# A change to a kernel

A Trainium2 kernel in Tile. Each change is traced through the code before it is run; then its result is given, and at the end why.

## The inputs

From the reference program:

~~~python
kernel_name = 'mk_gnn_resnorm_d2_gnn_r8_73d3f7'
~~~

The reference program's inputs, by name, type and shape:

~~~text
x: float32 [6250, 128]
src: int32 [106250]
dst: int32 [106250]
edge_type_40: int32 [106250]
edge_weight: float32 [106250]
L0_gnn_rFeatures: float32 [40, 128]
L0_gnn_relation_weights: float32 [40, 128, 128]
L0_gnn_loop_weight: float32 [128, 128]
L1_gnn_W1: float32 [128, 128]
L1_gnn_W2: float32 [128, 128]
L1_gnn_b1: float32 [1, 128]
L1_gnn_b2: float32 [1, 128]
~~~

## The kernel

This version passes the check below. Parts that the changes do not touch are left out, as marked.

~~~python
import math
from contextlib import ExitStack
import concourse.bass as bass
from concourse import mybir
F32 = mybir.dt.float32
F16 = mybir.dt.float16
I32 = mybir.dt.int32
AF = mybir.ActivationFunctionType
ALU = mybir.AluOpType
AX = mybir.AxisListType
PSUM = bass.MemoryType.PSUM
DRAM = bass.MemoryType.DRAM
P = 128
N, E, D, R = 6250, 106250, 128, 40
NT = 49
CH = 831
J = 11
BL = 11
PB = 22
MARGIN = 42
EPS = 1e-5
GS = 4
SX, SW = 2.0 ** 4, 2.0 ** 8
SA0 = 2.0 ** -2
SX1, SEW = 2.0 ** 12, 2.0 ** 8
NG = 15
GC = 32
CP = NG * GC
TX = NT + 4
GW = 256
SG = 2.0 ** 6
SLOTS = 4
RAW = 24
PERM = 0.27
NEG = 7
def span_tiles(c0, c1, reach):
    lo = (c0 * P * N) // E - MARGIN
    hi = -((-c1 * P * N) // E) + reach + MARGIN
    return max(0, lo // P), min(NT - 1, hi // P)
def blocks(first):
    return [(c, min(c + BL, CH) - c) + span_tiles(c, min(c + BL, CH) - 1, J) for c in range(first, CH, BL)]
B0 = blocks(0)
B1 = blocks(CP)
B2 = []
for g_ in range(NG):
    lo_ = (g_ * GC * P * N) // E - MARGIN
    for h_ in range(2):
        B2.append((max(0, (lo_ + h_ * P) // P), min(NT - 1, (lo_ + 2 * MARGIN + h_ * P + P - 1) // P)))
def touching(spans):
    return [[b for b, (lo, hi) in enumerate(spans) if lo <= t <= hi] for t in range(NT)]
TB = [touching(x) for x in ([b[2:] for b in B0], [b[2:] for b in B1], B2)]
OWN = [max(0, min(NT - 4, ((g * GC * P * N) // E - 30) // P)) for g in range(NG)]
def emit(tc, a, out, force=False):
    nc = tc.nc
    with ExitStack() as ctx:
        bad = ctx.enter_context(tc.tile_pool(name="bad", bufs=1)).tile([1, 1], I32, name="bad")
        with ExitStack() as fast:
            fast_path(fast, nc, tc, a, out, bad)
        if force:
            nc.vector.memset(bad, 1)
        v = nc.values_load(bad[0:1, 0:1], min_val=0, max_val=1)
        with tc.If(v > 0):
            with ExitStack() as gen:
                general_path(gen, nc, tc, a, out)
def general_path(ctx, nc, tc, a, out):
    pool = lambda name, bufs, **k: ctx.enter_context(tc.tile_pool(name=name, bufs=bufs, **k))
    cst, wk = pool("gcst", 1), pool("gwk", 1)
    dr = pool("gdr", 1, space=DRAM)
    ps = pool("gps", 1, space=PSUM)
    V, S, PE, G, SP = nc.vector, nc.scalar, nc.tensor, nc.gpsimd, nc.sync
    RW = D + 4
    rows = NT * P + P
    agg = dr.tile([rows, RW], F32, name="gagg")
    lap = dr.tile([rows, RW], F32, name="glap")
    x1 = dr.tile([NT * P, D], F32, name="gx1")
    eye, wr, iloop = (cst.tile(s, F32, name=n) for n, s in (("geye", [P, P]), ("gwr", [P, R, D]), ("giloop", [P, P])))
    w1, w2, b1, b2 = (cst.tile([P, P], F32, name=n) for n in ("gw1", "gw2", "gb1", "gb2"))
    iot = cst.tile([P, R], F32, name="giot")
    spare, tri, zero = (cst.tile(s, F32, name=n) for n, s in (("gspare", [P, 1]), ("gtri", [P, P]), ("gzero", [P, RW])))
    SP.dma_start(eye, a["eye"])
    SP.dma_start(wr, a["wrel"])
    SP.dma_start(iloop, a["loop"])
    SP.dma_start(w1, a["W1"])
    SP.dma_start(w2, a["W2"])
# ... lines 85 to 88 left out
    SP.dma_start(tri, a["tri"])
    V.tensor_tensor(out=iloop, in0=iloop, in1=eye, op=ALU.add)
    V.tensor_tensor(out=b1, in0=b1, in1=b2, op=ALU.add)
    V.memset(zero, 0.0)
# ... lines 93 to 95 left out
    def rsqrt(v):
        s, t = wk.tile([P, 1], F32, name="grs"), wk.tile([P, 1], F32, name="grt")
        S.activation(s, v, AF.Sqrt)
        V.reciprocal(s, s)
        V.tensor_tensor(out=t, in0=s, in1=s, op=ALU.mult)
        V.tensor_tensor(out=t, in0=t, in1=v, op=ALU.mult)
        V.tensor_scalar(t, t, -0.5, 1.5, op0=ALU.mult, op1=ALU.add)
        V.tensor_tensor(out=s, in0=s, in1=t, op=ALU.mult)
        return s
    def layer_norm(y):
        st, mv = wk.tile([P, 6], F32, name="gst"), wk.tile([P, 2], F32, name="gmv")
        V.bn_stats(st, y)
        V.bn_aggr(mv, st)
        ve = wk.tile([P, 1], F32, name="gve")
        V.tensor_scalar(ve, mv[:, 1:2], EPS, None, op0=ALU.add)
        r = rsqrt(ve)
        V.tensor_scalar(y, y, mv[:, 0:1], r[:, 0:1], op0=ALU.subtract, op1=ALU.mult)
    def flip(v, name):
        p = ps.tile([P, P], F32, name="gflip")
        PE.transpose(p, v, eye)
        o = wk.tile([P, P], F32, name=name)
        V.tensor_copy(o, p)
        return o
    def row_gather(name, table, idx, width):
        h = wk.tile([P, width], F32, name=name)
        G.indirect_dma_start(out=h, out_offset=None, in_=table,
                             in_offset=bass.IndirectOffsetOnAxis(ap=idx[:, 0:1], axis=0))
        return h
    def edges(layer):
        sums = lap if layer else agg
        with tc.For_i(0, CH, 1) as c:
            si, di, ti = (wk.tile([P, 1], I32, name=n) for n in ("gsi", "gdi", "gti"))
            for o, k in ((si, "srcT"), (di, "dstT"), (ti, "typT")):
                SP.dma_start(o, a[k][:, bass.ds(c, 1)])
            m = wk.tile([P, RW], F32, name="gm")
            V.memset(m, 0.0)
            h = row_gather("gh", x1 if layer else a["x"], si, D)
            if layer:
                w = wk.tile([P, 1], F32, name="gw")
                SP.dma_start(w, a["ewT"][:, bass.ds(c, 1)])
                V.tensor_scalar(m[:, 0:D], h, w[:, 0:1], None, op0=ALU.mult)
            else:
                tf = wk.tile([P, 1], F32, name="gtf")
                V.tensor_copy(tf, ti)
                V.tensor_scalar(m[:, D:D + 1], tf, R - 0.5, None, op0=ALU.is_lt)
                tm, tmi = wk.tile([P, 1], F32, name="gtm"), wk.tile([P, 1], I32, name="gtmi")
# ... lines 142 to 145 left out
                mask = wk.tile([P, R], F32, name="gmask")
                V.tensor_scalar(mask, iot, tf[:, 0:1], None, op0=ALU.is_equal)
                hT = flip(h, "ghT")
                for r in range(R):
                    p = ps.tile([P, P], F32, name="gmsg", bufs=2)
                    PE.matmul(p, hT, wr[:, r, :], start=True, stop=True)
                    V.scalar_tensor_tensor(m[:, 0:D], p, mask[:, r:r + 1], m[:, 0:D], op0=ALU.mult, op1=ALU.add)
            df = wk.tile([P, 1], F32, name="gdf")
            V.tensor_copy(df, di)
            dT = flip(df.to_broadcast([P, P]), "gdT")
            same = wk.tile([P, P], F32, name="gsame")
            V.tensor_scalar(same, dT, df[:, 0:1], None, op0=ALU.is_equal)
            p = ps.tile([P, RW], F32, name="gsum")
            PE.matmul(p, same, m, start=True, stop=True)
            old = row_gather("gold", sums, di, RW)
            V.tensor_tensor(out=old, in0=old, in1=p, op=ALU.add)
            before, nb = wk.tile([P, P], F32, name="gbefore"), wk.tile([P, 1], F32, name="gnb")
            V.tensor_tensor(out=before, in0=same, in1=tri, op=ALU.mult)
            V.tensor_reduce(nb, before, axis=AX.X, op=ALU.max)
            to, toi = wk.tile([P, 1], F32, name="gto"), wk.tile([P, 1], I32, name="gtoi")
# ... lines 166 to 170 left out
    def load(name, table, t, width):
        o = wk.tile([P, width], F32, name=name)
        SP.dma_start(o, table[bass.ds(t * P, P), :])
        return o
    edges(0)
    with tc.For_i(0, NT, 1) as t:
        g, y = load("gg", agg, t, RW), load("gy", a["x"], t, D)
        gT = flip(g[:, 0:D], "ggT")
        z = ps.tile([P, P], F32, name="gz")
        PE.matmul(z, gT, iloop, start=True, stop=True)
        dg = wk.tile([P, 1], F32, name="gdg")
        V.tensor_scalar(dg, g[:, D:D + 1], 1.0, None, op0=ALU.max)
        r = rsqrt(dg)
        hh = wk.tile([P, P], F32, name="ghh")
        S.activation(hh, z, AF.Relu, scale=r[:, 0:1])
        V.tensor_tensor(out=y, in0=y, in1=hh, op=ALU.add)
        layer_norm(y)
        SP.dma_start(x1[bass.ds(t * P, P), :], y)
    edges(1)
    with tc.For_i(0, NT, 1) as t:
        g, y = load("gg", lap, t, RW), load("gy", x1, t, D)
        gT, yT = flip(g[:, 0:D], "ggT"), flip(y, "gyT")
        aa, bb = wk.tile([P, P], F32, name="gaa"), wk.tile([P, P], F32, name="gbb")
        V.tensor_tensor(out=aa, in0=gT, in1=yT, op=ALU.add)
        V.tensor_tensor(out=bb, in0=gT, in1=yT, op=ALU.mult)
        z = ps.tile([P, P], F32, name="gz")
        PE.matmul(z, aa, w1, start=True, stop=False)
        PE.matmul(z, bb, w2, start=False, stop=True)
        o, ss, sq = (wk.tile(s, F32, name=n) for n, s in (("go", [P, P]), ("gss", [P, 1]), ("gsq", [P, P])))
        V.tensor_tensor(out=o, in0=z, in1=b1, op=ALU.add)
        V.scalar_tensor_tensor(o, o, 0.2, o, op0=ALU.mult, op1=ALU.max)
        S.activation(sq, o, AF.Square, accum_out=ss)
        V.tensor_scalar(ss, ss, 1e-24, None, op0=ALU.max)
        r = rsqrt(ss)
        V.scalar_tensor_tensor(y, o, r[:, 0:1], y, op0=ALU.mult, op1=ALU.add)
        layer_norm(y)
        SP.dma_start(out[bass.ds(t * P, P), :], y)
def fast_path(ctx, nc, tc, a, out, bad):
    V, S, PE, G, SP = nc.vector, nc.scalar, nc.tensor, nc.gpsimd, nc.sync
    def pools(stack):
        return lambda name, bufs, **k: stack.enter_context(tc.tile_pool(name=name, bufs=bufs, **k))
    pool = pools(ctx)
    cst = pool("cst", 1)
    dr = pool("dr", 1, space=DRAM)
    psS = pool("psS", 3, space=PSUM)
    psT = pool("psT", 1, space=PSUM)
    psC = pool("psC", 1, space=PSUM)
    psM = pool("psM", 2, space=PSUM)
    psZ = pool("psZ", 1, space=PSUM)
    table0 = dr.tile([NT * P, 2 * D], F16, name="table0")
    table1 = dr.tile([NT * P, 2 * D], F16, name="table1")
    x1d = dr.tile([NT * P, D], F32, name="x1d")
    slots = dr.tile([NG, TX * P], F16, name="slots")
    def tiles_of(t, n):
        return slice(t * P, (t + n) * P)
    srcT = cst.tile([P, CH], I32, name="srcT")
    key = cst.tile([P, CH], F32, name="key")
    rel = cst.tile([P, CH], F16, name="rel")
    ewh = cst.tile([P, CH], F16, name="ewh")
    ewl = cst.tile([P, CH], F16, name="ewl")
    io16 = cst.tile([P, R * J], F16, name="io16")
    eye = cst.tile([P, P], F32, name="eye")
    ey16 = cst.tile([P, P], F16, name="ey16")
    pid = cst.tile([P, 1], F32, name="pid")
    ones = cst.tile([P, 1], F32, name="ones")
    w1 = cst.tile([P, P], F32, name="w1")
    w2 = cst.tile([P, P], F32, name="w2")
    bias = cst.tile([P, P], F32, name="bias")
    ioj = cst.tile([P, J, PB], F16, name="ioj")
    io4 = cst.tile([P, GW, 4], F16, name="io4")
    nr = [cst.tile([rows, NT, SLOTS], F16, name=f"nr{i}") for i, rows in enumerate((BL * J, BL * J, P))]
    dsr = cst.tile([P, NG, 56], F16, name="dsr")
    wsl = cst.tile([P, NG, TX], F32, name="wsl")
    ok = cst.tile([P, 8], F32, name="ok")
# ... lines 245 to 247 left out
    whi = c0.tile([P, R, D], F16, name="whi")
    wlo = c0.tile([P, R, D], F16, name="wlo")
    rfh = c0.tile([R, D], F16, name="rfh")
    rfl = c0.tile([R, D], F16, name="rfl")
    iloop = c0.tile([P, P], F32, name="iloop")
    typ = c0.tile([P, CH], F16, name="typ")
    st16 = c0.tile([P, CP], F16, name="st16")
    sl16 = c0.tile([P, CP], F16, name="sl16")
    dg16 = c0.tile([P, CP], F16, name="dg16")
    rank = c0.tile([P, CP], F16, name="rank")
    ior = c0.tile([P, R, PB], F16, name="ior")
    iot = c0.tile([P, TX, GC], F16, name="iot")
    iok = c0.tile([P, P, GC // 2], F16, name="iok")
    seg = c0.tile([P, TX, GC], F16, name="seg")
    tri = c0.tile([P, P], F16, name="tri")
    ones40 = c0.tile([R, 1], F16, name="ones40")
    degp = c0.tile([BL * J, len(B0)], F16, name="degp")
    nid0 = c0.tile([BL * J, len(B0)], F32, name="nid0")
    nid1 = c0.tile([BL * J, len(B1)], F32, name="nid1")
    nid2 = c0.tile([P, 2 * NG], F32, name="nid2")
    neg = c0.tile([P, P], F16, name="neg")
    mxw = c0.tile([P, 4], F32, name="mxw")
    mxx = c0.tile([P, 13], F32, name="mxx")
# ... lines 271 to 274 left out
    def gather(table, c, raw=False):
        h = hp.tile([P, D] if raw else [P, 2 * D], F32 if raw else F16, name=f"h{c}", tag="h")
        G.indirect_dma_start(out=h, out_offset=None, in_=table,
                             in_offset=bass.IndirectOffsetOnAxis(ap=srcT[:, c:c + 1], axis=0))
        return h
    start = ExitStack()
    st = pools(start)("st", 2)
    dstT = st.tile([P, CH], I32, name="dstT", bufs=1)
    typT = st.tile([P, CH], I32, name="typT", bufs=1)
    dfi = st.tile([P, CH], I32, name="dfi", tag="tmp")
    dgi = st.tile([P, NG], I32, name="dgi", bufs=1)
# ... lines 286 to 288 left out
    SP.dma_start(dfi, a["dfirst"].to_broadcast([P, CH]))
    S.dma_start(dgi, a["gfirst"].to_broadcast([P, NG]))
    PF = 5
    hs = {c: gather(a["x"], c, True) for c in range(PF)}
    XP = 5
    PIECES = [(t, min(NT, t + XP)) for t in range(0, NT, XP)]
    def const(o, name):
        rows, n = o.shape[0], math.prod(o.shape[1:])
        f = o if len(o.shape) == 2 else o.rearrange("p a b -> p (a b)")
        for q in range(0, n, 512):
            m = min(512, n - q)
            t = st.tile([P, 512], F32, name=f"k_{name}{q}", tag="k")
            v = a[name][:, q:q + m]
            SP.dma_start(t[:rows, :m], v if v.shape[0] == rows else v.to_broadcast([rows, m]))
            S.activation(f[:, q:q + m], t[:rows, :m], AF.Copy)
    const(io16, "iota")
    relf = st.tile([P, CH], F32, name="relf", tag="tmp")
    V.tensor_tensor(out=relf, in0=dstT, in1=dfi, op=ALU.subtract)
    V.scalar_tensor_tensor(key, typT, float(J), relf, op0=ALU.mult, op1=ALU.add)
    V.tensor_copy(rel, relf)
    V.tensor_copy(typ, typT)
    for t0, t1 in PIECES:
        n = t1 - t0
        xp = st.tile([P, XP, D], F32, name=f"xs{t0}", tag="xs")
        stg = st.tile([P, XP, 2 * D], F16, name=f"stg{t0}", tag="stg")
        SP.dma_start(xp[:, :n, :], a["x"][t0 * P:t1 * P, :].rearrange("(t p) d -> p t d", p=P))
        S.activation(stg[:, :n, 0:D], xp[:, :n, :], AF.Copy, scale=SX)
        V.scalar_tensor_tensor(stg[:, :n, D:2 * D], xp[:, :n, :], SX, stg[:, :n, 0:D],
                               op0=ALU.mult, op1=ALU.subtract)
        SP.dma_start(table0[t0 * P:t1 * P, :].rearrange("(t p) d -> p t d", p=P), stg[:, :n, :])
# ... lines 319 to 325 left out
    for q in range(8):
        sl = slice(q * 5, q * 5 + 5)
        wr[q] = st.tile([P, 5, D], F32, name=f"wr{q}", tag="wr")
        SP.dma_start(wr[q], a["wrel"][:, sl, :])
        S.activation(whi[:, sl, :], wr[q], AF.Copy, scale=SW)
        V.scalar_tensor_tensor(wlo[:, sl, :], wr[q], SW, whi[:, sl, :], op0=ALU.mult, op1=ALU.subtract)
    rf = st.tile([R, D], F32, name="rf", bufs=1)
    bias2 = st.tile([P, P], F32, name="bias2", bufs=1)
    SP.dma_start(rf, a["rF"])
    SP.dma_start(iloop, a["loop"])
    SP.dma_start(w1, a["W1"])
    SP.dma_start(w2, a["W2"])
    SP.dma_start(bias, a["b1"].to_broadcast([P, D]))
    SP.dma_start(bias2, a["b2"].to_broadcast([P, D]))
    ew = st.tile([P, CH], F32, name="ew", tag="tmp")
# ... lines 341 to 343 left out
    V.memset(ok, 1.0)
    S.activation(rfh, rf, AF.Copy, scale=SX * SW)
    V.scalar_tensor_tensor(rfl, rf, SX * SW, rfh, op0=ALU.mult, op1=ALU.subtract)
    V.tensor_tensor(out=iloop, in0=iloop, in1=eye, op=ALU.add)
    V.tensor_tensor(out=bias, in0=bias, in1=bias2, op=ALU.add)
    S.activation(ewh, ew, AF.Copy, scale=SEW)
    V.scalar_tensor_tensor(ewl, ew, SEW, ewh, op0=ALU.mult, op1=ALU.subtract)
    for nid, name in ((nid0, "n0"), (nid1, "n1"), (nid2, "n2")):
        rows, n = nid.shape
        ni = st.tile([P, 80], I32, name=f"i_{name}", tag="ni")
        of = st.tile([P, 1], F32, name=f"o_{name}", tag="no")
# ... lines 355 to 363 left out
    for i, v in enumerate(nr):
        rows = v.shape[0]
        ni = st.tile([P, NT * SLOTS], I32, name=f"ni{i}", tag="nri")
        of = st.tile([P, NT * SLOTS], F32, name=f"of{i}", tag="nro")
        SP.dma_start(ni[:rows], a[f"nr{i}"])
        SP.dma_start(of[:rows], a[f"no{i}"])
        V.tensor_tensor(out=v.rearrange("p t s -> p (t s)"), in0=ni[:rows], in1=of[:rows], op=ALU.add)
# ... lines 371 to 375 left out
    sh = st.tile([P, CP], I32, name="sh", tag="tmp")
    V.tensor_scalar(sh, srcT[:, 0:CP], 7, None, op0=ALU.arith_shift_right)
    V.tensor_copy(st16, sh)
    sa = st.tile([P, CP], I32, name="sa", tag="tmp")
    V.tensor_scalar(sa, srcT[:, 0:CP], P - 1, None, op0=ALU.bitwise_and)
    V.tensor_copy(sl16, sa)
    V.tensor_tensor(out=dg16.rearrange("p (g k) -> p g k", k=GC),
                    in0=dstT[:, 0:CP].rearrange("p (g k) -> p g k", k=GC),
                    in1=dgi[:, :, None].to_broadcast([P, NG, GC]), op=ALU.subtract)
    start.close()
    gp0 = pool0("gp0", 2)
    pm = pool0("pm", 1)
    def hold(wk, col, rows, v, op, cmp, bound, absolute=False):
        m = wk.tile([P, 1], F32, name="hold", tag="hold")
        V.tensor_reduce(m[:rows], v, axis=AX.X, op=op, apply_absolute_value=absolute)
        V.scalar_tensor_tensor(ok[:rows, col:col + 1], m[:rows], bound, ok[:rows, col:col + 1], op0=cmp, op1=ALU.mult)
    def check_nodes(nid, name, col):
        rows, n = nid.shape
        lim = wk0.tile([P, 2 * len(B0)], F32, name=f"lim_{name}", tag="lim", bufs=1)
        t, u = (wk0.tile([P, len(B0)], F32, name=f"{x}_{name}", tag=x, bufs=1) for x in ("nlo", "nhi"))
        SP.dma_start(lim[:rows, :2 * n], a[name].to_broadcast([rows, 2 * n]))
        V.tensor_tensor(out=t[:rows, :n], in0=nid, in1=lim[:rows, 0:n], op=ALU.is_ge)
        V.tensor_tensor(out=u[:rows, :n], in0=nid, in1=lim[:rows, n:2 * n], op=ALU.is_le)
        V.tensor_tensor(out=t[:rows, :n], in0=t[:rows, :n], in1=u[:rows, :n], op=ALU.mult)
        hold(wk0, col, rows, t[:rows, :n], ALU.min, ALU.is_ge, 0.5)
    def check_w(q):
        V.tensor_reduce(mxw[:, q:q + 1], whi[:, q * 10:q * 10 + 10, :], axis=AX.XY, op=ALU.max,
                        apply_absolute_value=True)
    def check_rank():
        lim, t = (wk0.tile([P, CP], F16, name=x, tag=x, bufs=1) for x in ("rlim", "rt"))
        lim_f = wk0.tile([P, CP], F32, name="lim_f", bufs=1)
        SP.dma_start(lim_f, a["own"].to_broadcast([P, CP]))
        V.tensor_tensor(out=lim, in0=st16, in1=lim_f, op=ALU.subtract)
        V.tensor_scalar(t, lim, 3.0, None, op0=ALU.is_le)
        V.scalar_tensor_tensor(t, lim, 0.0, t, op0=ALU.is_ge, op1=ALU.mult)
        V.tensor_scalar(t, t, float(P), float(P), op0=ALU.mult, op1=ALU.add)
        V.tensor_tensor(out=t, in0=t, in1=rank, op=ALU.is_ge)
        hold(wk0, 6, P, t, ALU.min, ALU.is_ge, 0.5)
# ... lines 414 to 416 left out
    checks[54] = lambda: check_nodes(nid0, "lim0", 2)
    checks[58] = lambda: hold(wk0, 3, P, ewh, ALU.max, ALU.is_le, 1.25 * SEW, True)
    checks[62] = lambda: hold(wk0, 3, R, rfh, ALU.max, ALU.is_le, 12.0 * SX * SW, True)
    checks[66] = lambda: hold(wk0, 4, P, mxw, ALU.max, ALU.is_le, SW)
    checks[70] = lambda: hold(wk0, 4, P, mxw, ALU.max, ALU.is_ge, SW / 128)
    checks[74] = lambda: check_nodes(nid1, "lim1", 2)
    checks[78] = lambda: check_nodes(nid2, "lim2", 2)
    checks[82] = lambda: hold(wk0, 7, P, dg16, ALU.min, ALU.is_ge, 0.0)
    checks[86] = lambda: hold(wk0, 7, P, dg16, ALU.max, ALU.is_le, GW - 1.0)
    def verdict(wk):
        p = psM.tile([1, 8], F32, name="pok", tag="m")
        PE.matmul(p, ones, ok, start=True, stop=True)
        t, u = (wk.tile([1, 1], F32, name=n) for n in ("nok", "nbad"))
        V.tensor_reduce(t, p, axis=AX.X, op=ALU.add)
        V.tensor_scalar(u, t, 8.0 * P - 0.5, None, op0=ALU.is_lt)
        V.tensor_copy(bad, u)
    def batch(first, b):
        return list(range(first + b * PB, min(CH, first + (b + 1) * PB)))
    def rsqrt(wk, v, r, n, tag):
        s = wk.tile([P, GS], F32, name=f"{tag}_s", tag=f"{tag}_s")[:, :n]
        t = wk.tile([P, GS], F32, name=f"{tag}_t", tag=f"{tag}_t")[:, :n]
        S.activation(s, v, AF.Sqrt)
        V.reciprocal(s, s)
        V.tensor_tensor(out=t, in0=s, in1=s, op=ALU.mult)
        V.tensor_tensor(out=t, in0=t, in1=v, op=ALU.mult)
        V.tensor_scalar(t, t, -0.5, 1.5, op0=ALU.mult, op1=ALU.add)
        V.tensor_tensor(out=r, in0=s, in1=t, op=ALU.mult)
    def norm_gen(wk, y, n, o, tag):
        st = wk.tile([P, GS, 6], F32, name=f"st_{tag}", tag="st")
        mv = wk.tile([P, GS, 2], F32, name=f"mv_{tag}", tag="mv")
        ve = wk.tile([P, GS], F32, name=f"ve_{tag}", tag="ve")
        rs = wk.tile([P, GS], F32, name=f"rs_{tag}", tag="rs")
        for k in range(n):
            V.bn_stats(st[:, k, :], y[:, k, :])
        for k in range(n):
            V.bn_aggr(mv[:, k, :], st[:, k, :])
        V.tensor_scalar(ve[:, :n], mv[:, :n, 1], EPS, None, op0=ALU.add)
        yield
        rsqrt(wk, ve[:, :n], rs[:, :n], n, "nn")
        V.scalar_tensor_tensor(ve[:, :n], mv[:, :n, 0], -1.0, rs[:, :n], op0=ALU.mult, op1=ALU.mult)
        yield
        for k in range(n):
            S.activation(o[:, k, :], y[:, k, :], AF.Identity, bias=ve[:, k:k + 1], scale=rs[:, k:k + 1])
    class Sums:
        def __init__(self, wk, oh, layer, kinds):
            self.wk, self.oh, self.layer, self.kinds, self.at = wk, oh, layer, kinds, {}
            self.of = [[(f, b) for f in kinds for b in TB[f][t]] for t in range(NT)]
        def ready(self, t):
            return all(k in self.at for k in self.of[t])
        def put(self, keys, T, scale, tag):
            n = max(c + m for _, c, m in keys)
            ah = self.wk.tile([P, GW], F16, name=f"ah{tag}", tag="ah")
            al = self.wk.tile([P, GW], F16, name=f"al{tag}", tag="al")
            S.activation(ah[:, :n], T[:, :n], AF.Copy, scale=scale)
            V.scalar_tensor_tensor(al[:, :n], T[:, :n], scale, ah[:, :n], op0=ALU.mult, op1=ALU.subtract)
            yield
            for k, c, m in keys:
                tp = psM.tile([P, 2 * P], F16, name=f"tp{tag}_{c}", tag="m")
                PE.transpose(tp[:m, 0:P], ah[:, c:c + m], ey16)
                PE.transpose(tp[:m, P:2 * P], al[:, c:c + m], ey16)
                yield
                t = self.wk.tile([P, 2 * P], F16, name=f"at{tag}_{c}", tag="at", bufs=12 if self.layer else 10)
                S.activation(t[:m], tp[:m], AF.Copy)
                self.at[k] = (t, m)
                yield
        def node_tile(self, t, deg):
            ohs = {}
            for f in self.kinds:
                bs, rows = TB[f][t], nr[f].shape[0]
                if not bs:
                    continue
                m = max(self.at[f, b][1] for b in bs)
                o = self.oh.tile([P, P, SLOTS], F16, name=f"noh{self.layer}_{t}_{f}", tag="noh", bufs=3)
                V.tensor_tensor(out=o[:m], in0=nr[f][:m, t, None, :].to_broadcast([m, P, SLOTS]),
                                in1=io4[:m, 0:P, :], op=ALU.is_equal)
                for i, b in enumerate(bs):
                    m = self.at[f, b][1]
                    ohs[f, b] = o[:m, :, i]
            yield
            ps = psM.tile([P, P], F32, name=f"ag{self.layer}_{t}", tag="m")
            ks = self.of[t]
            for k in ks:
                w, m = self.at[k]
                PE.matmul(ps, w[:m, 0:P], ohs[k], start=k == ks[0], stop=False)
                PE.matmul(ps, w[:m, P:2 * P], ohs[k], start=False, stop=k == ks[-1])
            dg = None
            if deg is not None:
                dg = psM.tile([P, 1], F32, name=f"dg{t}", tag="m")
                for k in ks:
                    m = self.at[k][1]
                    PE.matmul(dg, ohs[k], deg[:m, k[1]:k[1] + 1], start=k == ks[0], stop=k == ks[-1])
            yield
            return ps, dg
    def node_onehot(wk, cs, tag):
        n = len(cs)
        joh = wk.tile([P, J, PB], F16, name=f"joh{tag}", tag="joh")
        V.tensor_tensor(out=joh[:, :, :n], in0=rel[:, None, cs[0]:cs[0] + n].to_broadcast([P, J, n]),
                        in1=ioj[:, :, :n], op=ALU.is_equal)
        return joh
    class Streams:
        def __init__(self, n):
            self.q = [[] for _ in range(n)]
        def step(self, which=None):
            for i, q in enumerate(self.q):
                if q and (which is None or i in which):
                    try:
                        next(q[0])
                    except StopIteration:
                        q.pop(0)
        def drain(self):
            while any(self.q):
                self.step()
    groups0 = [list(range(g, min(NT, g + GS))) for g in range(0, NT, GS)]
    open0 = {}
    sums0 = Sums(wk0, op, 0, (0,))
    def tile0_gen(t):
        g, i = divmod(t, GS)
        ts = groups0[g]
        n = len(ts)
        if i == 0:
            open0[g] = (psZ.tile([P, GS, P], F32, name=f"z{g}", tag="z"),
                        wk0.tile([P, GS], F32, name=f"dc{g}", tag="dc"),
                        gp0.tile([P, GS, P], F32, name=f"xg{g}", tag="xg"))
            SP.dma_start(open0[g][2][:, :n, :], a["x"][tiles_of(t, n), :].rearrange("(t p) d -> p t d", p=P))
        z, dc, xg = open0[g]
        ps, dg = yield from sums0.node_tile(t, degp)
        ag = wk0.tile([P, P], F32, name=f"agT{t}", tag="agT")
        S.activation(ag, ps, AF.Copy, scale=1.0 / SA0)
        V.tensor_copy(dc[:, i:i + 1], dg)
        yield
        PE.matmul(z[:, i, :], ag, iloop, start=True, stop=True)
        if t != ts[-1]:
            return
        nm = wk0.tile([P, GS], F32, name=f"nm{g}", tag="nm")
        V.tensor_scalar(dc[:, :n], dc[:, :n], 1.0, None, op0=ALU.max)
        rsqrt(wk0, dc[:, :n], nm[:, :n], n, "n0")
        yield
        h = gp0.tile([P, GS, P], F32, name=f"hh{g}", tag="hh")
        for k in range(n):
            S.activation(h[:, k, :], z[:, k, :], AF.Relu, scale=nm[:, k:k + 1])
        yield
        V.tensor_tensor(out=h[:, :n, :], in0=h[:, :n, :], in1=xg[:, :n, :], op=ALU.add)
        V.tensor_reduce(mxx[:, g:g + 1], xg[:, :n, :], axis=AX.XY, op=ALU.max, apply_absolute_value=True)
        yield
        yield from norm_gen(wk0, h, n, h, f"a{g}")
        yield
        sg = gp0.tile([P, GS, 2 * D], F16, name=f"sg{g}", tag="sg")
        S.activation(sg[:, :n, 0:D], h[:, :n, :], AF.Copy, scale=SX1)
        SP.dma_start(x1d[tiles_of(ts[0], n), :].rearrange("(t p) d -> p t d", p=P), h[:, :n, :])
        yield
        V.scalar_tensor_tensor(sg[:, :n, D:], h[:, :n, :], SX1, sg[:, :n, 0:D], op0=ALU.mult, op1=ALU.subtract)
        SP.dma_start(table1[tiles_of(ts[0], n), :].rearrange("(t p) d -> p t d", p=P), sg[:, :n, :])
    def bucket_gen(g):
        gs = slice(g * GC, (g + 1) * GC)
        own = OWN[g]
        bc = lambda v, n, w: v[:, None, :].to_broadcast([P, n, w])
        ot = pm.tile([P, TX, GC], F16, name=f"ot{g}", tag="ot")
        yield 0.95
        V.tensor_tensor(out=ot, in0=bc(st16[:, gs], TX, GC), in1=iot, op=ALU.is_equal)
        yield 0.0
        base = psM.tile([P, NT], F32, name=f"base{g}", tag="m")
        for k in range(GC):
            PE.matmul(base, tri, ot[:, 0:NT, k], start=k == 0, stop=k == GC - 1)
        yield 0.2
        V.tensor_tensor(out=ot[:, 0:NT, 0], in0=ot[:, 0:NT, 0], in1=base, op=ALU.add)
        pre = pm.tile([P, TX, GC], F16, name=f"pre{g}", tag="pre")
# ... lines 583 to 587 left out
        V.tensor_tensor(out=ot[:, 0:NT, 0], in0=st16[:, g * GC:g * GC + 1].to_broadcast([P, NT]),
                        in1=iot[:, 0:NT, 0], op=ALU.is_equal)
        yield 0.95
        V.tensor_tensor(out=pre, in0=pre, in1=ot, op=ALU.mult)
# ... lines 592 to 597 left out
        ov, no, rk = (pm.tile([P, GC], F16, name=f"{x}{g}", tag=x) for x in ("ov", "no", "rk"))
# ... lines 599 to 601 left out
        V.tensor_tensor(out=ot[:, NT:TX, :], in0=ot[:, own:own + 4, :], in1=bc(ov, 4, GC), op=ALU.mult)
        V.tensor_tensor(out=ot[:, own:own + 4, :], in0=ot[:, own:own + 4, :], in1=bc(no, 4, GC), op=ALU.mult)
        rr = []
        for q in range(2):
            yield 1.15
            r = pm.tile([P, P, GC // 2], F16, name=f"rr{g}_{q}", tag=f"rr{q}")
            V.tensor_tensor(out=r, in0=bc(rk[:, q * GC // 2:(q + 1) * GC // 2], P, GC // 2), in1=iok, op=ALU.is_equal)
            rr.append(r)
        pp = psM.tile([P, 4, TX], F32, name=f"pp{g}", tag="m")
        for q, pair in enumerate(((sl16, dg16), (ewh, ewl))):
            pay = pm.tile([P, 2, TX, GC], F16, name=f"pay{g}_{q}", tag="pay")
# ... lines 613 to 620 left out
        sf, wf = (pm.tile([P, TX], F32, name=f"{x}{g}", tag=x) for x in ("sf", "wf"))
        S.activation(sf, pp[:, 0, :], AF.Copy)
        S.activation(dsr[:, g, 0:TX], pp[:, 1, :], AF.Copy)
        S.activation(wf, pp[:, 2, :], AF.Copy, scale=SG / (SX1 * SEW))
        V.scalar_tensor_tensor(wsl[:, g, :], pp[:, 3, :], SG / (SX1 * SEW), wf, op0=ALU.mult, op1=ALU.add)
        yield 0.0
        tp = psM.tile([TX, P], F32, name=f"slt{g}", tag="m")
        PE.transpose(tp, sf, eye)
        yield 0.0
        sb = pm.tile([TX, P], F16, name=f"sb{g}", tag="sb")
# ... lines 631 to 633 left out
    def onehot(c):
        ohs[c] = op.tile([P, R * J], F16, name=f"oh{c}", tag="oh")
        V.tensor_scalar(ohs[c], io16, key[:, c:c + 1], None, op0=ALU.is_equal)
    def batch_start0(b):
        cs = batch(0, b)
        n = len(cs)
        toh = wk0.tile([P, R, PB], F16, name=f"toh{b}", tag="toh")
        V.tensor_tensor(out=toh[:, :, :n], in0=typ[:, None, cs[0]:cs[0] + n].to_broadcast([P, R, n]),
                        in1=ior[:, :, :n], op=ALU.is_equal)
        cur[b] = dict(toh=toh, joh=node_onehot(wk0, cs, f"0_{b}"),
                      cnt=psC.tile([R, PB * J], F32, name=f"cnt{b}", tag="cnt"),
                      hi=sp.tile([P, PB, R * J], F16, name=f"shi{b}", tag="shi"),
                      lo=sp.tile([P, PB, R * J], F16, name=f"slo{b}", tag="slo"))
    def chunk0(b, k, c, h):
        d = cur[b]
        if c < RAW:
            x = h
            h = hp.tile([P, 2 * D], F16, name=f"hh{c}", tag="h")
            S.activation(h[:, 0:D], x, AF.Copy, scale=SX)
            V.scalar_tensor_tensor(h[:, D:], x, SX, h[:, 0:D], op0=ALU.mult, op1=ALU.subtract)
        if c + 2 < CH:
            onehot(c + 2)
        oh = ohs.pop(c)
        ps = psS.tile([P, R * J], F32, name=f"s{c}", tag="s")
        PE.matmul(ps, h[:, 0:D], oh, start=True, stop=False)
        PE.matmul(ps, h[:, D:], oh, start=False, stop=True)
        PE.matmul(d["cnt"][:, k * J:(k + 1) * J], d["toh"][:, :, k], d["joh"][:, :, k], start=True, stop=True)
        S.activation(d["hi"][:, k, :], ps, AF.Copy)
        if c % NEG == NEG - 1:
            PE.matmul(ps, neg, d["hi"][:, k, :], start=False, stop=True, skip_group_check=True)
            S.activation(d["lo"][:, k, :], ps, AF.Copy)
        else:
            V.tensor_tensor(out=d["lo"][:, k, :], in0=ps, in1=d["hi"][:, k, :], op=ALU.subtract)
    def post0(b):
        d = cur.pop(b)
        n = len(batch(0, b))
        T = psT.tile([P, PB, J], F32, name=f"T{b}", tag="T")
        cn = wk0.tile([R, PB * J], F16, name=f"cn{b}", tag="cn")
        S.activation(cn[:, :n * J], d["cnt"][:, :n * J], AF.Copy)
        yield
        for r in range(R):
            sl = slice(r * J, (r + 1) * J)
            PE.matmul(T[:, :n, :], whi[:, r, :], d["hi"][:, :n, sl], start=r == 0, stop=False)
            PE.matmul(T[:, :n, :], whi[:, r, :], d["lo"][:, :n, sl], start=False, stop=False)
            PE.matmul(T[:, :n, :], wlo[:, r, :], d["hi"][:, :n, sl], start=False, stop=False)
            if r % 3 == 2:
                yield
        Tf = T[:, :, :].rearrange("p c j -> p (c j)")
        PE.matmul(Tf[:, :n * J], rfh, cn[:, :n * J], start=False, stop=False)
        PE.matmul(Tf[:, :n * J], rfl, cn[:, :n * J], start=False, stop=True)
        dp = psM.tile([BL * J, 2], F32, name=f"dp{b}", tag="m")
        keys = []
        for i in range(2):
            m = min(n * J - i * BL * J, BL * J)
            if m > 0:
                keys.append(((0, 2 * b + i), i * BL * J, m))
                PE.matmul(dp[:m, i:i + 1], cn[:, i * BL * J:i * BL * J + m], ones40, start=True, stop=True)
                V.tensor_copy(degp[:m, 2 * b + i:2 * b + i + 1], dp[:m, i:i + 1])
        yield
        yield from sums0.put(keys, Tf, SA0 / (SX * SW), f"0_{b}")
    str0 = Streams(2)
    nxt = [0]
    def post_tiles0(b):
        yield from post0(b)
        while nxt[0] < NT and sums0.ready(nxt[0]):
            str0.q[1].append(tile0_gen(nxt[0]))
            nxt[0] += 1
    gi, credit = 0, 0.0
    gq = bucket_gen(0)
    onehot(0)
    onehot(1)
    for c in range(CH):
        b, k = divmod(c, PB)
        pf = 5 if c < RAW else 9
        while len(hs) <= pf and c + len(hs) < CH:
            q = c + len(hs)
            hs[q] = gather(a["x"], q, True) if q < RAW else gather(table0, q)
        if c in checks:
            checks[c]()
        if c >= 36 and gq is not None:
            credit += PERM
            while credit > 0 and gq is not None:
                try:
                    credit -= next(gq) + 0.02
                except StopIteration:
                    gi += 1
                    gq = bucket_gen(gi) if gi < NG else None
        if k == 0:
            batch_start0(b)
        chunk0(b, k, c, hs.pop(c))
        if c == batch(0, b)[-1]:
            str0.q[0].append(post_tiles0(b))
        str0.step()
    while gq is not None:
        for _ in gq:
            pass
        gi += 1
        gq = bucket_gen(gi) if gi < NG else None
    str0.drain()
    check_rank()
    hold(wk0, 5, P, mxx, ALU.max, ALU.is_le, 15.0)
    hold(wk0, 5, P, mxx, ALU.max, ALU.is_ge, 0.25)
    verdict(wk0)
    l0.close()
    l1 = ctx.enter_context(ExitStack())
    pool1 = pools(l1)
    c1 = pool1("c1", 1)
    hp = pool1("hp1", 12)
    oh1 = pool1("oh1", 3)
    wk = pool1("wk1", 2)
    gp = pool1("gp1", 2)
    kp = pool1("kp", 2)
    x1s = c1.tile([P, NT, 2 * D], F16, name="x1s")
    for ts in groups0:
        SP.dma_start(x1s[:, ts[0]:ts[0] + len(ts), :],
                     table1[tiles_of(ts[0], len(ts)), :].rearrange("(t p) d -> p t d", p=P))
    sums1 = Sums(wk, oh1, 1, (1, 2))
    lists = [[t for t in range(NT) if TB[1][t]], []]
    lists[1] = [t for t in range(NT) if t not in lists[0]][::-1]
    lists = [[ts[i:i + GS] for i in range(0, len(ts), GS)] for ts in lists]
    where = {t: (s, ts) for s in range(2) for ts in lists[s] for t in ts}
    order = [[t for ts in lists[s] for t in ts] for s in range(2)]
    open1 = {}
    def tile1_gen(t):
        s, ts = where[t]
        n, i, g = len(ts), ts.index(t), ts[0]
        lo = min(ts)
        if i == 0:
            open1[g] = (gp.tile([P, GS, P], F32, name=f"lk{g}", tag=f"lk{s}"),
                        gp.tile([P, GS, P], F32, name=f"xg1_{g}", tag=f"xg{s}"))
            SP.dma_start(open1[g][1][:, :n, :], x1d[tiles_of(lo, n), :].rearrange("(t p) d -> p t d", p=P))
        lk, xg = open1[g]
        tr = psZ.tile([P, P], F32, name=f"tr{t}", tag="z")
        PE.transpose(tr, xg[:, t - lo, :], eye)
        ps, _ = yield from sums1.node_tile(t, None)
        lp, aa, bb, zb = (wk.tile([P, P], F32, name=f"{x}{t}", tag=x) for x in ("lp", "aa", "bb", "zb"))
        S.activation(lp, ps, AF.Copy)
        yield
        V.tensor_tensor(out=aa, in0=tr, in1=lp, op=ALU.add)
        V.tensor_tensor(out=bb, in0=tr, in1=lp, op=ALU.mult)
        yield
        zo = psM.tile([P, P], F32, name=f"zo{t}", tag="m")
        PE.matmul(zo, aa, w1, start=True, stop=False)
        PE.matmul(zo, bb, w2, start=False, stop=True)
        yield
        V.tensor_tensor(out=zb, in0=zo, in1=bias, op=ALU.add)
        V.scalar_tensor_tensor(lk[:, t - lo, :], zb, 0.2, zb, op0=ALU.mult, op1=ALU.max)
        if t != ts[-1]:
            return
        yield
        ss, rn = (wk.tile([P, GS], F32, name=f"{x}{g}", tag=f"{x}{s}") for x in ("ss", "rn"))
        sq = wk.tile([P, P], F32, name=f"sq{g}", tag="sq")
        for k in range(n):
            S.activation(sq, lk[:, k, :], AF.Square, accum_out=ss[:, k:k + 1])
        V.tensor_scalar(ss[:, :n], ss[:, :n], 1e-24, None, op0=ALU.max)
        yield
        rsqrt(wk, ss[:, :n], rn[:, :n], n, f"n1{s}")
        for k in range(n):
            V.scalar_tensor_tensor(lk[:, k, :], lk[:, k, :], rn[:, k:k + 1], xg[:, k, :], op0=ALU.mult, op1=ALU.add)
        yield from norm_gen(wk, lk, n, lk, f"b{g}")
        SP.dma_start(out[tiles_of(lo, n), :].rearrange("(t p) d -> p t d", p=P), lk[:, :n, :])
    str1 = Streams(3)
    done = [0, 0]
    def advance():
        for s in range(2):
            while done[s] < len(order[s]) and sums1.ready(order[s][done[s]]):
                str1.q[s].append(tile1_gen(order[s][done[s]]))
                done[s] += 1
    cur.clear()
    def batch_start1(b):
        cs = batch(CP, b)
        n = len(cs)
        joh = node_onehot(wk, cs, f"1_{b}")
        wj = []
        for nm, e in (("h", ewh), ("l", ewl)):
            w = wk.tile([P, J, PB], F16, name=f"wj{nm}{b}", tag=f"wj{nm}")
            V.tensor_tensor(out=w[:, :, :n], in0=joh[:, :, :n],
                            in1=e[:, None, cs[0]:cs[0] + n].to_broadcast([P, J, n]), op=ALU.mult)
            wj.append(w)
        cur[b] = (wj, psC.tile([P, PB, J], F32, name=f"L{b}", tag="cnt"))
    def chunk1(b, k, h):
        (wh, wl), T = cur[b]
        PE.matmul(T[:, k, :], h[:, 0:D], wh[:, :, k], start=True, stop=False)
        PE.matmul(T[:, k, :], h[:, 0:D], wl[:, :, k], start=False, stop=False)
        PE.matmul(T[:, k, :], h[:, D:], wh[:, :, k], start=False, stop=True)
    def post1(b):
        T = cur.pop(b)[1]
        n = len(batch(CP, b))
        keys = [((1, 2 * b + i), i * BL * J, min(n * J - i * BL * J, BL * J)) for i in range(2)
                if n * J > i * BL * J]
        yield from sums1.put(keys, T[:, :, :].rearrange("p c j -> p (c j)"), 1.0 / (SX1 * SEW), f"1_{b}")
        advance()
    def group_gen(g):
        kb = kp.tile([P, TX * P], F16, name=f"kb{g}", tag="kb")
        SP.dma_start(kb, slots[g:g + 1, :].to_broadcast([P, TX * P]))
        lap = psT.tile([P, GW], F32, name=f"lap{g}", tag="T")
        for q in range(0, TX, 4):
            n = min(4, TX - q)
            so = oh1.tile([P, 4 * P], F16, name=f"so{g}_{q}", tag="so")
            V.tensor_scalar(so[:, :n * P], kb[:, q * P:(q + n) * P], pid[:, 0:1], None, op0=ALU.is_equal)
            hh = psS.tile([P, 4, P], F32, name=f"g{g}_{q}", tag="s")
            gh, gl = (oh1.tile([P, 4, P], F16, name=f"{x}{g}_{q}", tag=x) for x in ("gh", "gl"))
            gw = oh1.tile([P, 4, P], F32, name=f"gw{g}_{q}", tag="gw")
            do = oh1.tile([P, GW, n], F16, name=f"do{g}_{q}", tag="do", bufs=4)
            V.tensor_tensor(out=do, in0=dsr[:, g, None, q:q + n].to_broadcast([P, GW, n]), in1=io4[:, :, 0:n],
                            op=ALU.is_equal)
            for i in range(n):
                t = q + i if q + i < NT else OWN[g] + q + i - NT
                PE.matmul(hh[:, i, :], so[:, i * P:(i + 1) * P], x1s[:, t, 0:D], start=True, stop=False)
                PE.matmul(hh[:, i, :], so[:, i * P:(i + 1) * P], x1s[:, t, D:], start=False, stop=True)
            for i in range(n):
                S.activation(gw[:, i, :], hh[:, i, :], AF.Copy, scale=wsl[:, g, q + i:q + i + 1])
            S.activation(gh[:, :n], gw[:, :n], AF.Copy)
            V.tensor_tensor(out=gl[:, :n], in0=gw[:, :n], in1=gh[:, :n], op=ALU.subtract)
            for i in range(n):
                PE.matmul(lap, gh[:, i, :], do[:, :, i], start=q + i == 0, stop=False)
                PE.matmul(lap, gl[:, i, :], do[:, :, i], start=False, stop=q + i == TX - 1)
            yield
        yield from sums1.put([((2, 2 * g), 0, P), ((2, 2 * g + 1), P, P)], lap, 1.0 / SG, f"g{g}")
        advance()
    PF = 9
    groups = iter(range(NG - 1, -1, -1))
    quads, due = NG * (-(-TX // 4) + 6), 0.0
    gather_q = []
    hs = {c: gather(table1, c) for c in range(CP, CP + PF)}
    posts = []
    for c in range(CP, CH):
        b, k = divmod(c - CP, PB)
        if c + PF < CH:
            hs[c + PF] = gather(table1, c + PF)
# ... lines 864 to 866 left out
        if c == batch(CP, b)[-1]:
            posts.append(post1(b))
        due += quads / (CH - CP)
        while due >= 1:
            due -= 1
            if not gather_q:
                g = next(groups, None)
                if g is not None:
                    gather_q.append(group_gen(g))
            str1.q[2] = gather_q
            str1.step({2})
# ... lines 878 to 882 left out
    for g in groups:
        gather_q.append(group_gen(g))
    str1.q[2] = gather_q
    for p in posts:
        for _ in p:
# ... lines 888 to 890 left out
def layout(np, x, src, dst, edge_type_40, edge_weight, L0_gnn_rFeatures, L0_gnn_relation_weights,
# ... lines 892 to 894 left out
    def cols(v, fill):
        v = np.concatenate([v, np.full(pad, fill, v.dtype)])
        return c(v.reshape(CH, P).T)
    dfirst = dst[::P]
    def nodes(bs):
        v = np.stack([np.concatenate([dfirst[c:c + n], np.repeat(dfirst[-1:], BL - n)]) for c, n, *_ in bs])
        return c_(np.repeat(v, J, axis=1).T)
    def limits(spans):
        return np.array([[lo * P for lo, _ in spans] + [hi * P + P - 1 for _, hi in spans]], np.float32)
    n0, n1 = nodes(B0), nodes(B1)
    n2 = c(np.repeat(np.repeat(dst[::P * GC][:NG], 2)[None, :], P, axis=0))
    jo = np.tile(np.arange(J), BL)[:, None]
    rel_nodes, rel_offs = [], []
    for f, (n, o) in enumerate(((n0, np.repeat(jo, n0.shape[1], 1)), (n1, np.repeat(jo, n1.shape[1], 1)),
                                (n2, np.arange(P)[:, None] + P * (np.arange(2 * NG) % 2)[None, :]))):
        pick = np.array([(TB[f][t] + [0] * SLOTS)[:SLOTS] for t in range(NT)]).ravel()
        rel_nodes.append(c(n[:, pick]))
        rel_offs.append(c((o[:, pick] - P * np.repeat(np.arange(NT), SLOTS)[None, :]).astype(np.float32)))
    f32 = lambda v: np.asarray(v, np.float32).reshape(1, -1)
    k = np.arange
    return {
# ... lines 916 to 920 left out
        "dfirst": c(dfirst[None, :]),
        "gfirst": c(dst[::P * GC][None, :NG]),
        "n0": n0, "n1": n1, "n2": n2,
        "lim0": limits([b[2:] for b in B0]), "lim1": limits([b[2:] for b in B1]), "lim2": limits(B2),
# ... lines 925 to 931 left out
        "seg": f32(np.tile(k(GC) > 0, TX)),
        "iok": f32(np.repeat(k(P) + 1, GC // 2)),
        "pid": k(P, dtype=np.float32)[:, None],
        "joff": np.tile(k(J, dtype=np.float32), BL)[:, None],
# ... lines 936 to 943 left out
def kernel(**inputs):
    import numpy as np
    import concourse.bacc as bacc
    import concourse.tile as tile
    from concourse.bass_utils import run_bass_kernel_spmd
    nc = bacc.Bacc("TRN2", target_bir_lowering=False, num_devices=1)
    arrays = {f"in_{k}": v for k, v in layout(np, **{k: np.asarray(v) for k, v in inputs.items()}).items()}
    a = {k[3:]: nc.dram_tensor(k, v.shape, mybir.dt.from_np(v.dtype), kind="ExternalInput").ap()
         for k, v in arrays.items()}
    out = nc.dram_tensor("out_0", (NT * P, D), F32, kind="ExternalOutput").ap()
    with tile.TileContext(nc) as tc:
        emit(tc, a, out)
    r = run_bass_kernel_spmd(nc, [arrays], core_ids=[0])
    return r.results[0]["out_0"][:N]
~~~

## The check

Each version is built for the chip and then run in the instruction-level simulator with its race detector on. The run must end, and the outputs must be finite and agree with the reference within bounds. A version can fail by a data race, a semaphore race, a deadlock, NaN or inf, wrong values, a read of memory that it has not written, or a refusal by the build. The simulator fills memory that was never written with NaN and refuses most reads of bytes that still belong to an earlier tile. Tile gives a tile its slot at its first write; tiles of one tag take their slots in the order in which the code first writes them, while other ready work may be reordered; a deadlock over slots is found when the kernel is built.

## Change 1, to the kernel above

~~~diff
--- before.py
+++ after.py
@@ -23,7 +23,7 @@
 SX, SW = 2.0 ** 4, 2.0 ** 8
 SA0 = 2.0 ** -2
 SX1, SEW = 2.0 ** 12, 2.0 ** 8
-NG = 15
+NG = 14
 GC = 32
 CP = NG * GC
 TX = NT + 4
@@ -31,6 +31,8 @@
 SG = 2.0 ** 6
 SLOTS = 4
 RAW = 24
+TS = 7
+NS = 3
 PERM = 0.27
 NEG = 7
 def span_tiles(c0, c1, reach):
@@ -212,11 +214,10 @@
     pool = pools(ctx)
     cst = pool("cst", 1)
     dr = pool("dr", 1, space=DRAM)
-    psS = pool("psS", 3, space=PSUM)
+    psS = pool("psS", NS, space=PSUM)
     psT = pool("psT", 1, space=PSUM)
     psC = pool("psC", 1, space=PSUM)
-    psM = pool("psM", 2, space=PSUM)
-    psZ = pool("psZ", 1, space=PSUM)
+    psM = pool("psM", 6 - NS, space=PSUM)
     table0 = dr.tile([NT * P, 2 * D], F16, name="table0")
     table1 = dr.tile([NT * P, 2 * D], F16, name="table1")
     x1d = dr.tile([NT * P, D], F32, name="x1d")
@@ -534,28 +535,27 @@
         ts = groups0[g]
         n = len(ts)
         if i == 0:
-            open0[g] = (psZ.tile([P, GS, P], F32, name=f"z{g}", tag="z"),
+            open0[g] = (gp0.tile([P, GS, P], F32, name=f"hh{g}", tag="hh"),
                         wk0.tile([P, GS], F32, name=f"dc{g}", tag="dc"),
                         gp0.tile([P, GS, P], F32, name=f"xg{g}", tag="xg"))
             SP.dma_start(open0[g][2][:, :n, :], a["x"][tiles_of(t, n), :].rearrange("(t p) d -> p t d", p=P))
-        z, dc, xg = open0[g]
+        h, dc, xg = open0[g]
         ps, dg = yield from sums0.node_tile(t, degp)
         ag = wk0.tile([P, P], F32, name=f"agT{t}", tag="agT")
         S.activation(ag, ps, AF.Copy, scale=1.0 / SA0)
         V.tensor_copy(dc[:, i:i + 1], dg)
         yield
-        PE.matmul(z[:, i, :], ag, iloop, start=True, stop=True)
+        z = psM.tile([P, P], F32, name=f"z{t}", tag="m")
+        PE.matmul(z, ag, iloop, start=True, stop=True)
+        S.activation(h[:, i, :], z, AF.Relu)
         if t != ts[-1]:
             return
         nm = wk0.tile([P, GS], F32, name=f"nm{g}", tag="nm")
         V.tensor_scalar(dc[:, :n], dc[:, :n], 1.0, None, op0=ALU.max)
         rsqrt(wk0, dc[:, :n], nm[:, :n], n, "n0")
         yield
-        h = gp0.tile([P, GS, P], F32, name=f"hh{g}", tag="hh")
         for k in range(n):
-            S.activation(h[:, k, :], z[:, k, :], AF.Relu, scale=nm[:, k:k + 1])
-        yield
-        V.tensor_tensor(out=h[:, :n, :], in0=h[:, :n, :], in1=xg[:, :n, :], op=ALU.add)
+            V.scalar_tensor_tensor(h[:, k, :], h[:, k, :], nm[:, k:k + 1], xg[:, k, :], op0=ALU.mult, op1=ALU.add)
         V.tensor_reduce(mxx[:, g:g + 1], xg[:, :n, :], axis=AX.XY, op=ALU.max, apply_absolute_value=True)
         yield
         yield from norm_gen(wk0, h, n, h, f"a{g}")
@@ -671,12 +671,11 @@
         cn = wk0.tile([R, PB * J], F16, name=f"cn{b}", tag="cn")
         S.activation(cn[:, :n * J], d["cnt"][:, :n * J], AF.Copy)
         yield
-        for r in range(R):
-            sl = slice(r * J, (r + 1) * J)
-            PE.matmul(T[:, :n, :], whi[:, r, :], d["hi"][:, :n, sl], start=r == 0, stop=False)
-            PE.matmul(T[:, :n, :], whi[:, r, :], d["lo"][:, :n, sl], start=False, stop=False)
-            PE.matmul(T[:, :n, :], wlo[:, r, :], d["hi"][:, :n, sl], start=False, stop=False)
-            if r % 3 == 2:
+        for i in range(3 * R):
+            r, q = divmod(i, 3)
+            w, v = ((whi, "hi"), (whi, "lo"), (wlo, "hi"))[q]
+            PE.matmul(T[:, :n, :], w[:, r, :], d[v][:, :n, r * J:(r + 1) * J], start=i == 0, stop=False)
+            if i % TS == TS - 1:
                 yield
         Tf = T[:, :, :].rearrange("p c j -> p (c j)")
         PE.matmul(Tf[:, :n * J], rfh, cn[:, :n * J], start=False, stop=False)
@@ -690,11 +689,14 @@
                 PE.matmul(dp[:m, i:i + 1], cn[:, i * BL * J:i * BL * J + m], ones40, start=True, stop=True)
                 V.tensor_copy(degp[:m, 2 * b + i:2 * b + i + 1], dp[:m, i:i + 1])
         yield
-        yield from sums0.put(keys, Tf, SA0 / (SX * SW), f"0_{b}")
-    str0 = Streams(2)
+        return keys, Tf
+    str0 = Streams(3)
     nxt = [0]
     def post_tiles0(b):
-        yield from post0(b)
+        keys, T = yield from post0(b)
+        str0.q[2].append(put0(b, keys, T))
+    def put0(b, keys, T):
+        yield from sums0.put(keys, T, SA0 / (SX * SW), f"0_{b}")
         while nxt[0] < NT and sums0.ready(nxt[0]):
             str0.q[1].append(tile0_gen(nxt[0]))
             nxt[0] += 1
@@ -739,7 +741,7 @@
     pool1 = pools(l1)
     c1 = pool1("c1", 1)
     hp = pool1("hp1", 12)
-    oh1 = pool1("oh1", 3)
+    oh1 = pool1("oh1", 5)
     wk = pool1("wk1", 2)
     gp = pool1("gp1", 2)
     kp = pool1("kp", 2)
@@ -763,7 +765,7 @@
                         gp.tile([P, GS, P], F32, name=f"xg1_{g}", tag=f"xg{s}"))
             SP.dma_start(open1[g][1][:, :n, :], x1d[tiles_of(lo, n), :].rearrange("(t p) d -> p t d", p=P))
         lk, xg = open1[g]
-        tr = psZ.tile([P, P], F32, name=f"tr{t}", tag="z")
+        tr = psM.tile([P, P], F32, name=f"tr{t}", tag="m")
         PE.transpose(tr, xg[:, t - lo, :], eye)
         ps, _ = yield from sums1.node_tile(t, None)
         lp, aa, bb, zb = (wk.tile([P, P], F32, name=f"{x}{t}", tag=x) for x in ("lp", "aa", "bb", "zb"))
~~~

### Trace

1. The hunks in order.
- `NG` 15 to 14: `CP` goes from 480 to 448. This resizes `st16`, `sl16`, `dg16`, `rank`, `dsr`, `wsl`, `slots`, `nid2`, `nid1`, `B1`, `B2`, `OWN`.
- New constants `TS = 7`, `NS = 3`.
- PSUM pools: `psS` stays at 3 slots, `psM` goes from 2 to 3 slots (tag "m"), `psZ` (tag "z") is removed.
- `tile0_gen`: `open0[g]` holds the SBUF tile `h` (tag "hh"). `z` becomes a per-tile [128,128] tile of tag "m". Relu is done per tile, scale and residual in one `scalar_tensor_tensor`.
- `post0`: the same 120 matmuls into `T`, with a yield every 7.
- `post0` returns `keys, Tf`. `sums0.put` moves to a third stream, `put0`.
- `oh1` goes from 3 to 5 bufs.
- `tile1_gen`: `tr` moves from tag "z" to tag "m".

2. PSUM banks. Before: 3+1+1+2+1 = 8. After: 3+1+1+3 = 8. The largest "m" tile is `tp` at [128,256] f16 or `z`/`tr` at 512 bytes, under one 2 KiB bank. The count fits.

3. `NG = 14` shapes. `B1` has ceil((831-448)/11) = 35 blocks, under the 80 columns of `ni`. 2*28 = 56 and 2*35 = 70 fit `lim` of width 2*76. Does `TB` stay within `SLOTS` = 4? A block of 11 chunks covers about 83 nodes, and block lengths and margins are unchanged; only the phase of `B1` shifts. A block span is about 83+95 nodes, so a 128-node tile meets about (128+170)/83 = 3.6 blocks, that is 3 or 4. `B2` and `OWN` lose their last entries only. The last batch of layer 1 is 383-17*22 = 9 chunks, 99 columns, one key (1,34), which is the last index of `B1`. The indices agree.

4. `tile0_gen` arithmetic. `nm` is the rsqrt of a value at least 1, so it is positive and relu(z)*nm = relu(z*nm). `h[:, i, :]` is written by `S.activation(h[:, i, :], z, AF.Relu)` for each i of the group, and stream 1 runs generators one after the other, so all n slices exist before the last tile reads them. ScalarE reads PSUM, which is legal; the VectorE instruction has SBUF operands only. Slots: `z` is written and read within one step, after `ps` and `dg` have been read. `ps` and `dg` are held across one yield (2 slots), as before. A `tp` of stream 2 is held across one yield too: 2+1 = 3 slots. `dp` of stream 0 and the bucket tiles could be a fourth; `dp` is written and read in one step. Whether it meets all three held depends on the step phase, so this is a possible cycle and is left open.

5. `post0` and `T` (`psT`, 1 slot). i runs 0..119 with r = i//3 and the order (whi,hi), (whi,lo), (wlo,hi), `start` only at i = 0: the same sum. `put0(b)` is queued on stream 2 in the step where `post_tiles0(b)` ends, and since q[2] comes later in `step`, it starts in that same step if q[2] is empty. Its first segment holds both reads of `T`. `put` takes 1+2*2 = 5 yields against 22 chunks per batch, so q[2] is empty. `post0(b+1)` first writes its `T` only after a yield. `post0` needs 1+17+1 yields plus the end, 20 steps, within 22. The reads of `T{b}` precede the write of `T{b+1}` in code.

6. `tile1_gen`, one tile alone. In tag "m": `tr` is written by `PE.transpose(tr, xg[:, t - lo, :], eye)`; `ps` by the matmuls of `node_tile`; `ps` is read by `S.activation(lp, ps, AF.Copy)`; `tr` is last read by `V.tensor_tensor(out=bb, in0=tr, in1=lp, op=ALU.mult)`; then `zo`. By step: step 1 writes `tr` and yields in `node_tile`; step 2 writes `ps`; step 3 reads `ps`; step 4 reads `tr`; step 5 writes `zo`; step 6 reads it. So `tr` cannot be released until `ps` has had a slot. One stream needs 2 slots, plus one `tp` from a `put`, which is 3.

7. Do two `tile1_gen` run together? `advance` fills `str1.q[0]` from `lists[0]` (tiles touched by `B1`, from node 448*128*6250/106250 = 3373, tile 26 upward) and `str1.q[1]` from the lower tiles in descending order, as `groups` runs g = 13 down to 0. Both progress during the chunk loop: 383 chunks, `quads` = 14*(14+6) = 280 steps of stream 2, about 27 chunks per group. Group 13 covers nodes from 3132, and each finished group readies about 2 lower tiles, 6 or more steps each; each finished batch readies one or two upper tiles every 22 chunks. The lines that step streams 0 and 1 (878 to 882, 888 to 890) are left out. The two queues, the tags `f"lk{s}"`, `f"xg{s}"` per stream and `step(which)` show that they are built to interleave.

8. Two streams in tag "m". With A and B in the same phase the code order of first writes is `trA`, `trB`, `psA`, `psB`. `trA`, `trB`, `psA` take the 3 slots. `psB` waits for a release. The read of `psA` comes one step later in code, on ScalarE, and depends only on the `psA` matmuls, which are ahead of `psB`. So `psA` is released and `psB` proceeds. This pairing alone closes.

9. Add a `tp` from `sums1.put` (stream 2, or `posts`). Order `trA`, `trB`, `tp`, `psA`: `tp` is read by `S.activation(t[:m], tp[:m], AF.Copy)`, which needs only the transposes and an "at" slot, so it is released and `psA` gets the slot. The general rule for a cycle through tag "m" alone: it needs all 3 slots held by tiles whose readers wait on a later "m" tile. Only `tr` has that property directly, and at most two `tr` are waiting at once. This also closes step 4: readers of `ps`, `dg`, `tp`, `dp`, `z` need no later "m" tile. `base` and `pp` have readers in `bucket_gen`, which ran with 2 slots and now have 3.

10. Indirect holds through SBUF tags with 2 bufs. `lp` A and B fill tag "lp"; a third `lp` belongs to the next tile of a stream, after its predecessor's reads in code. With B offset: `trA`, `psA`, `trB`, then `psB` after `psA` is released; `zoA` needs `aa`, `bb`, after `trA` is read. `zo` is read into `zb`, and `zb` into `lk`, whose slot depends on earlier groups. A state `trA`, `trB`, `zo` of an earlier tile resolves since that `zo` reader is independent. An "at" slot (12 bufs) is freed by `node_tile` matmuls into `ps`; a `tp` waiting on that with both `tr` held would cycle only if its slot's readers come later in code, and that order does not depend on the pool of `tr`. The earlier version had one "z" slot for both streams, and that constraint is gone.

11. SBUF. `oh1` per buf: `so` 1024, `gh` 1024, `gl` 1024, `gw` 2048 bytes; `do` and `noh` have their own bufs. Growth is 2*5120 = 10 KiB in layer 1, where the layer 0 pools are closed and `x1s` (25 KiB) and `kb` (27 KiB) dominate. Layer 0 keeps the same "hh" tag and shrinks with `CP`. Far from 208 KiB in layer 1.

12. Weighing. No fault is certain. The riskiest new access is `tr` in tag "m", held until `ps` is read with two streams and a `tp` sharing 3 slots; it is closed by `S.activation(lp, ps, AF.Copy)` and the copy out of `tp` needing no later "m" tile. A slot deadlock through the left-out stepping lines remains the main possibility. The forecast is that the version passes.

Verdict before the run: it passes the check (chance of passing: 72 in 100).

### Result

The version passed the check.

## Why change 1 passed

A near version deadlocked:

~~~text
DeadlockException: Deadlock detected!
Tile xg1_18_24716 (needed by I-24717, InstDMACopy from kernel.py::766) is waiting for a slot of tag 'xg1' of pool 'gp1' (bufs=2); all of that tag's slots are held by xg1_22_23225, xg1_26_21422.
Tile xg1_35_24958 (needed by I-24959, InstDMACopy from kernel.py::766) is waiting for a slot of tag 'xg0' of pool 'gp1' (bufs=2); all of that tag's slots are held by xg1_27_20881, xg1_31_22793.
Tile ag1_30_22152 (needed by I-22153, InstMatmult from kernel.py::501) is waiting for a slot of tag 'm' of pool 'psM' (bufs=2); all of that tag's slots are held by tr24_22108, tr30_22104.
[cut]
~~~

From that version to this one:

~~~diff
--- before.py
+++ after.py
@@ -24,5 +24,5 @@
 SA0 = 2.0 ** -2
 SX1, SEW = 2.0 ** 12, 2.0 ** 8
-NG = 15
+NG = 14
 GC = 32
 CP = NG * GC
@@ -33,5 +33,5 @@
 RAW = 24
 TS = 7
-NS = 4
+NS = 3
 PERM = 0.27
 NEG = 7
@@ -742,5 +742,5 @@
     c1 = pool1("c1", 1)
     hp = pool1("hp1", 12)
-    oh1 = pool1("oh1", 3)
+    oh1 = pool1("oh1", 5)
     wk = pool1("wk1", 2)
     gp = pool1("gp1", 2)
~~~

The weakest point is `tr` joining tag "m". In `tile1_gen`, `PE.transpose(tr, xg[:, t - lo, :], eye)` takes a slot first, and `tr` is last read by `V.tensor_tensor(out=bb, in0=tr, in1=lp, op=ALU.mult)`, where `lp` is copied out of `ps`, a later tile of the same tag. So each `tr` holds its slot until its `ps` has had one. The rule comes from the code: with two tile streams, tag "m" needs two slots for the `tr` tiles and one more for a `ps`.

`psM = pool("psM", 6 - NS, space=PSUM)` with `NS = 3` gives three. The third slot turns over because the readers of `ps`, `tp` and `zo` need no later "m" tile of their own stream.

The near version had `NS = 4`, so two slots, as its message says: `ag1_30_22152`, the `ps` of tile 30, waits on 'psM' (bufs=2), held by `tr24_22108` and `tr30_22104`, one from each stream. `tr30` cannot be released before that `ps` exists, and `tr24` cannot be released before its own `ps`, a tile of the same full tag, exists. The waits on tags 'xg1' and 'xg0' likely follow from the stalled streams. That deadlock is found while building and gives no program. In the original kernel `tr` sat in `psZ`, outside tag "m". Changing `NS` alone was not run.

On a chip. No chip run of this version is shown, and a pass in the simulator leaves that open.

The trace in hindsight. Steps 6, 8 and 9 decided it: only two `tr` wait at once, leaving a third slot for `ps`.

Step 3 is false in "A block span is about 83+95 nodes": a block starts over 10 chunks, 75 nodes, plus `J` = 11 and twice `MARGIN` = 84, about 170, the figure its own division used; 3.6 stands. Step 2 is false about the largest "m" tile: `pp` at `[P, 4, TX]` in F32 takes 4*53*4 = 848 bytes, more than 512; it still fits one 2 KiB bank, so the count of 8 stands.

Step 7 guessed that the streams interleave, from left-out stepping lines; the near message, with `tr24` and `tr30` held together, supports it. Step 11 rested on a partial sum. The pass settles the slot doubts of steps 4, 10 and 12 and the space for this build.

To carry over. When a PSUM tile moves into a shared tag, check whether its last reader depends on a later tile of that tag. If so, count one held slot for each interleaved stream that can hold such a tile at the same time and require at least one slot more, or keep that tile outside the tag, as `psZ` did.
